# Softmax-denominator sums of the last attention batches divided among the Pool, Vector and Tensor engines

A Trainium2 kernel in raw Bass, reviewed for correctness before it was run.

## The reference

~~~python
import numpy as np
import jax
import jax.numpy as jnp
def _softmax(x, axis=-1):
    return jax.nn.softmax(x, axis=axis)
def _gelu(x):
    return jax.nn.gelu(x, approximate=True)
def _silu(x):
    return jax.nn.silu(x)
def _sigmoid(x):
    return jax.nn.sigmoid(x)
def _layernorm(x, axis=-1, eps=1e-05):
    m = jnp.mean(x, axis=axis, keepdims=True)
    v = jnp.var(x, axis=axis, keepdims=True)
    return (x - m) / jnp.sqrt(v + eps)
def _scatter_add(tgt, idx, src, axis=0):
    return tgt.at[idx].add(src)
def _segment_sum(src, seg, n):
    return jax.ops.segment_sum(src, seg, n)
kernel_name = 'mk_decoder_preln_d1_seqx_r8_e9bd60'
def setup_inputs(seed: int=0):
    np.random.seed(seed)
    _w = jnp.asarray
    def _rec_inputs():
        import jax
        import jax.numpy as jnp
        _rk = jax.random.key(seed)
        x = -0.0003929 + 0.9999 * jax.random.normal(jax.random.fold_in(_rk, 1), (16, 56, 512), jnp.float32)
        _lenS = 56 - jax.random.randint(jax.random.fold_in(_rk, 7), (16,), 0, max(1, 56 // 4) + 1, jnp.int32)
        _lenS2 = 1500 - jax.random.randint(jax.random.fold_in(_rk, 8), (16,), 0, max(1, 1500 // 4) + 1, jnp.int32)
        _ctx_4096P = jax.random.normal(jax.random.fold_in(_rk, 11), (16, 16, 512), jnp.float32)
        _ctx_4096c = jax.random.dirichlet(jax.random.fold_in(_rk, 511), 0.3 * jnp.ones((16,), jnp.float32), (16, 1500))
        _ctx_4096t = jnp.einsum('bsk,bkd->bsd', _ctx_4096c, _ctx_4096P)
        _ctx_4096t = _ctx_4096t * jax.lax.rsqrt(jnp.mean(jnp.square(_ctx_4096t)) + 1e-12) * 0.953939
        ctx_4096 = 2.81802e-05 + 1.00001 * (_ctx_4096t + 0.3 * jax.random.normal(jax.random.fold_in(_rk, 611), (16, 1500, 512), jnp.float32))
        return (x, ctx_4096)
    x, ctx_4096 = _rec_inputs()
    def _L0_attn_setup():
        import jax, jax.numpy as jnp
        import numpy as np
        B, S, D = (2, 256, 512)
        NH, NKV = (32, 8)
        HD = D // NH
        NREP = NH // NKV
        SCALE = HD ** (-0.5)
        key = jax.random.key(seed)
        kx, kq, kk, kv, ko = jax.random.split(key, 5)
        s = 0.02
        return {'x': jax.random.normal(kx, (B, S, D), dtype=jnp.float32), 'wq': jax.random.normal(kq, (D, NH * HD), dtype=jnp.float32) * s, 'wk': jax.random.normal(kk, (D, NKV * HD), dtype=jnp.float32) * s, 'wv': jax.random.normal(kv, (D, NKV * HD), dtype=jnp.float32) * s, 'wo': jax.random.normal(ko, (NH * HD, D), dtype=jnp.float32) * s}
    _L0_attn_all = _L0_attn_setup()
    _L0_attn_in = {k: v for k, v in _L0_attn_all.items() if k in ('wq', 'wk', 'wv', 'wo')}
    del _L0_attn_all
    def _L0_xattn_setup():
        import jax, jax.numpy as jnp
        import numpy as np
        B, N, NKV = (2, 256, 256)
        E = 512
        H = 16
        HD = E // H
        LQ = E // 8
        LKV = E // 16
        key = jax.random.key(seed)
        ks = jax.random.split(key, 6)
        Q = jax.random.normal(ks[0], (B, N, E), dtype=jnp.float32)
        K = jax.random.normal(ks[1], (B, NKV, E), dtype=jnp.float32)
        Wq_d = jax.random.normal(ks[2], (E, LQ), dtype=jnp.float32) / np.sqrt(E)
        W_qk = jax.random.normal(ks[3], (LQ, H * LKV), dtype=jnp.float32) / np.sqrt(LQ)
        Wkv_d = jax.random.normal(ks[4], (E, LKV), dtype=jnp.float32) / np.sqrt(E)
        Wv_u = jax.random.normal(ks[5], (LKV, H * HD), dtype=jnp.float32) / np.sqrt(LKV)
        return {'Q': Q, 'K': K, 'Wq_d': Wq_d, 'W_qk': W_qk, 'Wkv_d': Wkv_d, 'Wv_u': Wv_u}
    _L0_xattn_all = _L0_xattn_setup()
    _L0_xattn_in = {k: v for k, v in _L0_xattn_all.items() if k in ('Wq_d', 'W_qk', 'Wkv_d', 'Wv_u')}
    del _L0_xattn_all
    def _L0_ffn_setup():
        import jax, jax.numpy as jnp
        import numpy as np
        B, T, D_IN, D_OUT = (8, 256, 512, 512)
        N_LORAS, RANK = (16, 32)
        SCALING = 1.0
        key = jax.random.key(seed)
        ks = jax.random.split(key, 8)
        std = 1.0 / D_IN ** 0.5
        x = jax.random.normal(ks[0], (B, T, D_IN), dtype=jnp.float32)
        idx = jax.random.randint(ks[1], (B,), 0, N_LORAS)
        gate = jax.nn.one_hot(idx, N_LORAS, dtype=jnp.float32)
        kernel = jax.random.normal(ks[2], (D_IN, D_OUT), dtype=jnp.float32) * std
        bias = jnp.zeros((D_OUT,), dtype=jnp.float32)
        lora_A = jax.random.normal(ks[3], (N_LORAS, RANK, D_IN), dtype=jnp.float32) * std
        lora_B = jax.random.normal(ks[4], (N_LORAS, D_OUT, RANK), dtype=jnp.float32) * 0.01
        lora_A_shared = jax.random.normal(ks[5], (RANK, D_IN), dtype=jnp.float32) * std
        lora_B_shared = jax.random.normal(ks[6], (D_OUT, RANK), dtype=jnp.float32) * 0.01
        return {'x': x, 'gate': gate, 'kernel': kernel, 'bias': bias, 'lora_A': lora_A, 'lora_B': lora_B, 'lora_A_shared': lora_A_shared, 'lora_B_shared': lora_B_shared}
    _L0_ffn_all = _L0_ffn_setup()
    _L0_ffn_in = {k: v for k, v in _L0_ffn_all.items() if k in ('gate', 'kernel', 'bias', 'lora_A', 'lora_B', 'lora_A_shared', 'lora_B_shared')}
    del _L0_ffn_all
    return {'x': x, 'ctx_4096': ctx_4096, 'L0_attn_wq': _L0_attn_in['wq'], 'L0_attn_wk': _L0_attn_in['wk'], 'L0_attn_wv': _L0_attn_in['wv'], 'L0_attn_wo': _L0_attn_in['wo'], 'L0_xattn_Wq_d': _L0_xattn_in['Wq_d'], 'L0_xattn_W_qk': _L0_xattn_in['W_qk'], 'L0_xattn_Wkv_d': _L0_xattn_in['Wkv_d'], 'L0_xattn_Wv_u': _L0_xattn_in['Wv_u'], 'L0_ffn_gate': _L0_ffn_in['gate'], 'L0_ffn_kernel': _L0_ffn_in['kernel'], 'L0_ffn_bias': _L0_ffn_in['bias'], 'L0_ffn_lora_A': _L0_ffn_in['lora_A'], 'L0_ffn_lora_B': _L0_ffn_in['lora_B'], 'L0_ffn_lora_A_shared': _L0_ffn_in['lora_A_shared'], 'L0_ffn_lora_B_shared': _L0_ffn_in['lora_B_shared']}
def reference(x, ctx_4096, L0_attn_wq, L0_attn_wk, L0_attn_wv, L0_attn_wo, L0_xattn_Wq_d, L0_xattn_W_qk, L0_xattn_Wkv_d, L0_xattn_Wv_u, L0_ffn_gate, L0_ffn_kernel, L0_ffn_bias, L0_ffn_lora_A, L0_ffn_lora_B, L0_ffn_lora_A_shared, L0_ffn_lora_B_shared):
    import jax
    import jax.numpy as jnp
    def _L0_attn_ref(x, wq, wk, wv, wo):
        import jax, jax.numpy as jnp
        import numpy as np
        B, S, D = (2, 256, 512)
        NH, NKV = (32, 8)
        HD = D // NH
        NREP = NH // NKV
        SCALE = HD ** (-0.5)
        b, s, _ = x.shape
        q = (x @ wq).reshape(b, s, NH, HD)
        k = (x @ wk).reshape(b, s, NKV, HD)
        v = (x @ wv).reshape(b, s, NKV, HD)
        k = jnp.repeat(k, NREP, axis=2)
        v = jnp.repeat(v, NREP, axis=2)
        scores = jnp.einsum('bihd,bjhd->bhij', q, k) * SCALE
        causal = jnp.tril(jnp.ones((s, s), dtype=bool))
        scores = jnp.where(causal, scores, jnp.finfo(scores.dtype).min)
        attn = jax.nn.softmax(scores, axis=-1)
        out = jnp.einsum('bhij,bjhd->bihd', attn, v)
        out = out.reshape(b, s, NH * HD)
        return out @ wo
    def _L0_xattn_ref(Q, K, Wq_d, W_qk, Wkv_d, Wv_u):
        import jax, jax.numpy as jnp
        import numpy as np
        B, N, NKV = (2, 256, 256)
        E = 512
        H = 16
        HD = E // H
        LQ = E // 8
        LKV = E // 16
        b, n, _ = Q.shape
        nkv = K.shape[1]
        C_q = Q @ Wq_d
        C_kv = K @ Wkv_d
        CqWqk = (C_q @ W_qk).reshape(b, n, H, LKV)
        scores = jnp.einsum('bnhl,bkl->bhnk', CqWqk, C_kv) / jnp.sqrt(jnp.asarray(LKV, dtype=Q.dtype))
        attn = jax.nn.softmax(scores, axis=-1)
        V_up = (C_kv @ Wv_u).reshape(b, nkv, H, HD)
        out = jnp.einsum('bhnk,bkhd->bnhd', attn, V_up)
        return out.reshape(b, n, H * HD)
    def _L0_ffn_ref(x, gate, kernel, bias, lora_A, lora_B, lora_A_shared, lora_B_shared):
        import jax, jax.numpy as jnp
        import numpy as np
        B, T, D_IN, D_OUT = (8, 256, 512, 512)
        N_LORAS, RANK = (16, 32)
        SCALING = 1.0
        base_out = jnp.matmul(x, kernel) + bias
        b = gate.shape[0]
        x_flat = x.reshape(b, -1, x.shape[-1])
        A_eff = jnp.einsum('bn,nri->bri', gate, lora_A)
        B_eff = jnp.einsum('bn,nor->bor', gate, lora_B)
        Ax = jnp.einsum('bri,bti->btr', A_eff, x_flat)
        delta_flat = jnp.einsum('bor,btr->bto', B_eff, Ax)
        Ax_s = jnp.einsum('ri,bti->btr', lora_A_shared, x_flat)
        delta_flat = delta_flat + jnp.einsum('or,btr->bto', lora_B_shared, Ax_s)
        delta = delta_flat.reshape(x.shape[:-1] + (kernel.shape[-1],))
        return base_out + (SCALING * delta).astype(base_out.dtype)
    x = x + _L0_attn_ref(_layernorm(x, axis=-1), L0_attn_wq, L0_attn_wk, L0_attn_wv, L0_attn_wo)
    x = x + _L0_xattn_ref(_layernorm(x, axis=-1), ctx_4096, L0_xattn_Wq_d, L0_xattn_W_qk, L0_xattn_Wkv_d, L0_xattn_Wv_u)
    x = x + _L0_ffn_ref(_layernorm(x, axis=-1), L0_ffn_gate, L0_ffn_kernel, L0_ffn_bias, L0_ffn_lora_A, L0_ffn_lora_B, L0_ffn_lora_A_shared, L0_ffn_lora_B_shared)
    return x
_drawn_inputs = setup_inputs
def setup_inputs(seed=0):
    import zlib
    import numpy as np
    out = dict(_drawn_inputs(seed))
    spreads = {'L0_ffn_bias': (0.0, 0.1)}
    factors = {'L0_attn_wq': 6.385, 'L0_attn_wk': 6.392}
    for name, (base, spread) in spreads.items():
        noise = np.random.default_rng([zlib.crc32(name.encode()), seed]).standard_normal(out[name].shape)
        drawn = base * np.exp(spread * noise) if base else spread * noise
        out[name] = jnp.asarray(drawn.astype(out[name].dtype))
    for name, factor in factors.items():
        out[name] = (out[name] * factor).astype(out[name].dtype)
    return out
~~~

## The kernel before

This version passed the check below.

Parts that the change does not touch are left out, as marked.

~~~python
from contextlib import ExitStack
import concourse.bass as bass
from concourse import mybir
F32 = mybir.dt.float32
F32R = mybir.dt.float32r
ALU = mybir.AluOpType
ACT = mybir.ActivationFunctionType
AX = mybir.AxisListType
B, S, D = 16, 56, 512
PAIRS = B // 2
SLOT = 64
CH = D // 128
G, R, HD = 8, 4, 16
H, L = 16, 32
LQ = D // 8
NK = 1500
KT = NK // 4
KC = 125
KG = KT // KC
HN = H * S
HALF = HN // 2
ROWT = HN // 128
KP = NK // 3
PIECES = ROWT * 3
RANK, NL = 32, 16
EPS = 1e-5
NEG = -1e30
PR = 8
STB = 2
MXB = 3
GROUPS = 2 * KG
ADDS = 4 * KG - 1
LOOP_BODIES = 2
FIRST_LOOPED, LAST_LOOPED = 1, 6
IDENT_MADE, MASKS_MADE, PADS_MADE, ALL_MADE = 2, 6, 11, 13
PIECES_IN = [3, 2, 4, 3, 0, 0, 0, 3, 4, 1, 3, 0]
STEPS = [
# ... lines 38 to 50 left out
BANK = {"Ah": (1, 0), "A": (1, 0), "CT": (1, 0), "MT": (0, 1), "T1": 1, "K": 1, "Qh": 0, "Q1": 0,
        "S0": 1, "S1": 0, "S2": 1, "S3": 0, "V": 0, "P0": 1, "P1": 0, "P2": 1, "P3": 0, "O1": 0, "Y": 1,
        "DN": 1, "Wh": 0, "W1": 0, "DT": 1, "YT": 1, "T2": 0, "CQ": 0, "H": 1, "T3": 0,
        "F1": 0, "Fh": 1, "F2": 1}
def steps_of(i, g):
    if i == PAIRS:
        for name in LAST_STEPS.get(g, []):
            yield name, PAIRS - 1
        return
    done = sum(PIECES_IN[g // GROUPS * GROUPS:g + 1])
    done += sum(w for h in range(g // GROUPS * GROUPS, g) for name, w in STEPS[h] if name == "M")
    for name, w in STEPS[g]:
        if name == "M":
            if 2 * i + g // GROUPS < B:
                yield name, range(done, done + w)
            done += w
            continue
        n = {"n": i + 1, "f": i - 1, "a": 2 * i + 1, "b": 2 * i + 2, "m": 2 * i, "o": 2 * i + 1}[w]
        if 0 <= n < (PAIRS if w in "nf" else B):
            yield name, n
LAST_STEPS = {6: ["XC"], 7: ["DN", "Y"], 8: ["DT"], 9: ["YT", "N2"], 10: ["T3"], 11: ["F1", "Fh", "F2"]}
def pieces_within(g):
    done = sum(PIECES_IN[g // GROUPS * GROUPS:g])
    done += sum(w for h in range(g // GROUPS * GROUPS, g) for name, w in STEPS[h] if name == "M")
    return range(done, done + PIECES_IN[g])
def decoder_layer(nc, x, ctx_t, wq, wk, wv, wo, wq_d, w_qk, wkv_d, wv_u, gate_t, kern, bias,
                  lora_a, lora_b, lora_as, lora_bs, out):
    with ExitStack() as stack:
        rates = {}
        def sb(name, shape, dt=F32):
            return stack.enter_context(nc.sbuf_tensor(name, shape, dt))
        def bank(name):
            return stack.enter_context(nc.psum_tensor(name, [128, 512], F32))
        def sem(name, per_pair):
            s = stack.enter_context(nc.semaphore(name))
            rates[s.name] = per_pair * LOOP_BODIES
            return s
        ctx_sb = sb("ctx_sb", [128, 2, CH, NK])
        wq_sb = sb("wq_sb", [128, CH, D])
        wk_sb = sb("wk_sb", [128, CH, 128])
# ... lines 91 to 99 left out
        c_st = sb("c_st", [98, 4, NK], F32R)
        c_nat = sb("c_nat", [KC, 4, KG, 128])
        q_st = sb("q_st", [98, 2, 2, HN], F32R)
        q_hl = sb("q_hl", [128, 2, 2, HN // 4], F32R)
        p_ring = sb("p_ring", [KC, PR, HALF])
        acc = sb("acc", [KC, 2, H, 128])
        ox = sb("ox", [128, H, 2, S])
        p1 = sb("p1", [128, R * G, SLOT])
        p1t = sb("p1t", [128, G // 2, R, 128])
        x_sb = sb("x_sb", [128, 2, D])
# ... lines 110 to 142 left out
        lora_raw = [spare[:, 0:2048], spare[:, 2048:4096]]
        lora_eff = [p_ring[0:64, :, :].rearrange("p a b -> p (a b)"),
                    acc[0:64, :, :, :].rearrange("p a h s -> p (a h s)")]
        st_ps = [bank(f"st_ps{n}") for n in range(STB)]
        mx_ps = [bank(f"mx_ps{n}") for n in range(MXB)]
        pv_ps = bank("pv_ps")
        mi_ps = [bank(f"mi_ps{n}") for n in range(2)]
        a_eff = nc.dram_tensor("a_eff", [PAIRS, D, RANK], F32).ap()
        b_eff = nc.dram_tensor("b_eff", [PAIRS, RANK, D], F32).ap()
# ... lines 152 to 166 left out
        m_in = [sem(f"m_in{n}", 32) for n in range(2)]
        q_in = [sem(f"q_in{n}", 0) for n in range(2)]
        for s in q_in:
            rates[s.name] = 16 * 12
        y_out = sem("y_out", 32)
        pool_c = sem("pool_c", 0)
        dve_c = sem("dve_c", 0)
        lora_ps = sem("lora_ps", 0)
        lora_sb = sem("lora_sb", 0)
        ln = [sem("ln0", 3), sem("ln1", 4), sem("ln2", 5)]
        ln_eps = [sem(f"ln_eps{n}", 1) for n in range(3)]
        x3_base = sem("x3_base", 1)
        ln_pow = [sem(f"ln_pow{n}", 1) for n in range(3)]
        st_done = sem("st_done", 48)
        exp_done = sem("exp_done", 48)
        pv_done = sem("pv_done", 12)
        ox_sb = sem("ox_sb", 4)
        acc_done = sem("acc_done", 4 * ADDS)
        mx_done = sem("mx_done", 2 * PIECES)
        red_done = sem("red_done", 2 * PIECES)
        nm_step = sem("nm_step", 2 * 3)
        ps = {}
        for name in BANK:
            if name[-1] == "h":
                continue
            ps[name] = sem("ps_" + name, 2 if name in ("A", "CT", "MT") else 1)
        t1_sb = sem("t1_sb", 1)
        k_sb = sem("k_sb", 2)
        v_sb = sem("v_sb", 4)
        q1_sb = sem("q1_sb", 1)
        s1_sb = sem("s1_sb", 4)
        soft = sem("soft", 4)
        soft_e = sem("soft_e", 2)
        soft_n = sem("soft_n", 6)
        pt_sb = sem("pt_sb", 4)
        o1_sb = sem("o1_sb", 1)
        t2_sb = sem("t2_sb", 1)
# ... lines 204 to 217 left out
        def step_bank(name, n):
            if n == PAIRS - 1 and name in ("DN", "DT"):
                return mx_ps[int(name == "DT")]
            b = BANK[name]
            return mi_ps[b[n % 2] if isinstance(b, tuple) else b]
        def lora_bank(q):
            return [*st_ps, *mx_ps, pv_ps][q % 6]
        block = stack.enter_context(nc.Block())
        def counter(at):
# ... lines 227 to 240 left out
        def _(sp):
# ... lines 242 to 248 left out
            def load_x(n):
                if n >= 2:
                    sp.wait_ge(ln[1], due(ln[1], 4 * (n - 2) + 1))
                for h in range(2):
                    dma(x_sb[h * SLOT:h * SLOT + S, n % 2, :], x[pair_index(n), h]).then_inc(x_in[n % 2], 16)
            def load_ctx(b):
                if b >= 2:
# ... lines 256 to 286 left out
            def store_y(n):
                sp.wait_ge(f2_sb, due(f2_sb, n + 1))
                for h in range(2):
                    dma(out[pair_index(n), h], x3n[h * SLOT:h * SLOT + S, :]).then_inc(y_out, 16)
            sp.wait_ge(dve_c, due(dve_c, 1))
            load_x(0)
# ... lines 293 to 304 left out
            for half in range(2):
                dma(wqk_sb[half * LQ:(half + 1) * LQ, :], w_qk).then_inc(w_cross, 16)
            for t in range(4):
                dma(wvu_sb[t * L:(t + 1) * L, :], wv_u).then_inc(w_cross, 16)
# ... lines 309 to 336 left out
            run_bodies(sp, at, body)
            sp.wait_ge(y_out, due(y_out, 32 * PAIRS + 16))
        @block.tensor
        def _(pe):
# ... lines 341 to 343 left out
            def four_transposes(bank_, src):
                for c in range(4):
                    last = pe.transpose(bank_[:, c * 128:(c + 1) * 128], src[:, c * 128:(c + 1) * 128], ident[:, :])
                return last
            def queries(o, heads):
                for r in heads:
                    for c in range(CH):
                        last = mm(o[:, r * 128:(r + 1) * 128], wq_sb[:, c, r * 128:(r + 1) * 128],
                                  xnt[:, c, :], start=(c == 0), stop=(c == CH - 1))
                return last
            def latents(o, slot, chunks):
                for c in chunks:
                    for t in range(4):
# ... lines 357 to 359 left out
            def step(name, n, i=0, g=0):
# ... lines 361 to 424 left out
                elif name == "CQ":
                    pe.wait_ge(t2_sb, due(t2_sb, n + 1))
                    for c in range(CH // 2):
                        for half in range(2):
                            k = half * (CH // 2) + c
                            last = mm(o[half * LQ:(half + 1) * LQ, 0:128], wqd_sb[:, k, :], xnt[:, k, :],
                                      start=(c == 0), stop=(c == CH // 2 - 1))
                elif name == "H":
# ... lines 433 to 435 left out
                    for j in range(4):
                        for t in range(4):
                            head = 4 * t + j
                            last = mm(o[t * L:(t + 1) * L, j * 2 * S:(j + 1) * 2 * S],
                                      wqk_sb[:, head * L:(head + 1) * L],
                                      cqt[:, :].rearrange("p (b s) -> p b s", b=2)[:, :, 0:S], start=True, stop=True)
                elif name == "Ah":
                    if n % 2 == 0 and n:
                        pe.wait_ge(s1_sb, due(s1_sb, 2 * n + 3))
                    pe.wait_ge(ctx_in[slot], due(ctx_in[slot], 16 * (n // 2 + 1)))
                    latents(o, slot, (0, 1))
                    return
                elif name == "A":
                    last = latents(o, slot, (2, 3))
                elif name == "CT":
                    pe.wait_ge(a_f, due(a_f, n + 1))
                    for k in range(KG):
                        last = pe.transpose(o[0:KC, k * 128:(k + 1) * 128], ct_f[:, k * KC:(k + 1) * KC], ident[:, :])
                elif name == "MT":
                    if n % 2 == 0 and n + 2 < B:
                        pe.wait_ge(s1_sb, due(s1_sb, 2 * n + 8))
                    if n == B - 2:
                        pe.wait_ge(ct_sb, due(ct_sb, B))
                    if n % 2 and n + 1 < B:
                        pe.wait_ge(qh_lo, due(qh_lo, n // 2 + 2))
                    pe.wait_ge(nm_step, due(nm_step, 3 * n + 3))
                    last = pe.transpose(o[0:2 * ROWT, 0:128],
                                        nm_hl[:, :, :].rearrange("p a j -> p (a j)").bitcast(F32), ident[:, :])
                elif name == "Y":
                    if n + 2 >= PAIRS:
                        pe.wait_ge(f2_sb, due(f2_sb, n))
                    pe.wait_ge(ox_sb, due(ox_sb, 4 * n + 4))
                    for h in range(H):
                        t, q = h % 4, h // 4
                        last = mm(o[t * 32:(t + 1) * 32, q * 2 * S:(q + 1) * 2 * S], wvu_sb[:, h * L:(h + 1) * L],
                                  ox[:, h, :, :].rearrange("p b s -> p (b s)"), start=True, stop=True)
                elif name == "DN" and n == PAIRS - 1:
                    pe.wait_ge(acc_done, due(acc_done, 2 * ADDS * (B - 1)))
                    for t in range(4):
                        last = mm(o[t * L:(t + 1) * L, :].rearrange("p (q b s) -> p q b s", q=4, b=2)[:, :, 0, 0:S],
                                  ones[0:KC, :], acc[:, slot, t:H:4, 0:S], start=True, stop=True)
                elif name == "DN":
                    pe.wait_ge(yu_sb, due(yu_sb, n + 1))
                    pe.wait_ge(acc_done, due(acc_done, 4 * ADDS * (n + 1)))
                    for t in range(4):
                        last = mm(o[t * L:(t + 1) * L, :], ones[0:KC, :], acc[:, slot, t:H:4, :], start=True, stop=True)
                elif name == "DT":
                    pe.wait_ge(dn_sb, due(dn_sb, n + 1))
                    last = four_transposes(o, den)
                elif name == "YT":
                    pe.wait_ge(r_sb, due(r_sb, n + 1))
                    pe.wait_ge(yu_sb, due(yu_sb, n + 1))
                    last = four_transposes(o, y_t[:, :, :].rearrange("p q s -> p (q s)"))
                elif name == "T3":
                    if n + 2 == PAIRS:
                        pe.wait_ge(mt_sb, due(mt_sb, B - 1))
                    pe.wait_ge(ln[2], due(ln[2], 5 * n + 5))
                    last = four_transposes(o, x3n)
                elif name == "F1":
                    pe.wait_ge(t3_sb, due(t3_sb, n + 1))
                    pe.wait_ge(ab_in, due(ab_in, 32 * (n + 1)))
                    for c in range(CH):
                        last = mm(o[0:2 * RANK, 0:128], a_sb[:, c, :], xnt[:, c, :],
                                  start=(c == 0), stop=(c == CH - 1))
                elif name == "Fh":
                    if 2 * n + 3 < B:
                        pe.wait_ge(mt_sb, due(mt_sb, 2 * n + 4))
                    for c in range(CH // 2):
                        mm(o[:, :], xnt[:, c, :], kern_sb[:, c, :], start=(c == 0), stop=False)
                    return
                elif name == "F2":
                    for c in range(CH // 2, CH):
                        mm(o[:, :], xnt[:, c, :], kern_sb[:, c, :], start=False, stop=False)
                    pe.wait_ge(f1_sb, due(f1_sb, n + 1))
                    last = mm(o[:, :], ax_t[:, :], b_sb[:, :], start=False, stop=True)
                last.then_inc(ps[name], 1)
            def scores(b, g, t):
                unit = b * 24 + g * 4 + t
                half, k = g // KG, g % KG
                if g == 0 and t == 0:
                    pe.wait_ge(m_in[b % 2], due(m_in[b % 2], 32 * (b // 2 + 1)))
                if unit >= STB:
                    pe.wait_ge(exp_done, due(exp_done, unit - STB + 1))
                mm(st_ps[unit % STB][0:KC, 0:HALF], c_st[:, b % 4, t * KT + k * KC:t * KT + (k + 1) * KC],
                   q_st[:, b // 2 % 2, b % 2, half * HALF:(half + 1) * HALF],
                   start=True, stop=True).then_inc(st_done, 1)
            def sums(b, g):
                half, k = g // KG, g % KG
                pe.wait_ge(exp_done, due(exp_done, b * 24 + g * 4 + 4))
                if g == 0:
                    pe.wait_ge(ct_sb, due(ct_sb, b + 1))
                if k == 0 and b * 2 + half:
                    pe.wait_ge(ox_sb, due(ox_sb, b * 2 + half))
                for t in range(4):
                    unit = b * 24 + g * 4 + t
                    last = mm(pv_ps[t * L:(t + 1) * L, 0:HALF], c_nat[:, b % 4, k, t * L:(t + 1) * L],
                              p_ring[:, unit % PR, :], start=(k == 0), stop=(k == KG - 1))
                last.then_inc(pv_done, 1)
            def last_counts(g):
                b, half, k = B - 1, g // KG, g % KG
                pe.wait_ge(exp_done, due(exp_done, b * 24 + g * 4 + 4))
                if g == 0:
                    pe.wait_ge(red_done, due(red_done, B * PIECES))
                for u in range(4):
                    ring = p_ring[:, (b * 24 + g * 4 + u) % PR, :].rearrange("p (q t s) -> p t q s", q=2, t=4)
                    for t in range(4):
                        cells = mx_ps[0][t * L:(t + 1) * L, :].rearrange("p (q b s) -> p q b s", q=4, b=2)
                        mm(cells[:, half * 2:half * 2 + 2, 1, 0:S], ones[0:KC, :], ring[:, t, :, :],
                           start=(k == 0 and u == 0), stop=(k == KG - 1 and u == 3))
            def maxima(b, p):
                j, k = p // 3, p % 3
                if p == 0:
                    pe.wait_ge(cst_in[b % 4], due(cst_in[b % 4], 16 * 12 * (b // 4 + 1)))
                    pe.wait_ge(q_in[b // 2 % 2], due(q_in[b // 2 % 2], 16 * 12 * (b // 4 + 1)))
                if b * PIECES + p >= MXB:
                    pe.wait_ge(red_done, due(red_done, b * PIECES + p - MXB + 1))
                mm(mx_ps[(b * PIECES + p) % MXB][:, 0:KP], q_st[0:96, b // 2 % 2, b % 2, j * 128:(j + 1) * 128],
                   c_st[0:96, b % 4, k * KP:(k + 1) * KP], start=True, stop=True).then_inc(mx_done, 1)
            def lora_factors(since, until):
                pe.wait_ge(raw_in, due(raw_in, 16 * 3))
                pe.wait_ge(dve_c, due(dve_c, 4))
                for q in range(since, until):
                    if q >= 6:
                        pe.wait_ge(lora_sb, due(lora_sb, q - 5))
                    mm(lora_bank(q)[0:64, :], gkron[:, :, :].rearrange("p i e -> p (i e)"),
                       lora_raw[q // 4][:, q % 4 * 512:(q % 4 + 1) * 512], start=True, stop=True)\
                        .then_inc(lora_ps, 1)
            pe.wait_ge(pool_c, due(pool_c, IDENT_MADE))
# ... lines 564 to 580 left out
            pe.wait_ge(pool_c, due(pool_c, PADS_MADE))
            for name in ("CQ", "H"):
                step(name, 0)
            pe.wait_ge(w_ffn, due(w_ffn, 16 * 3))
            pe.wait_ge(y_out, due(y_out, 16))
            pe.wait_ge(lora_sb, due(lora_sb, 8))
            pe.wait_ge(pool_c, due(pool_c, ALL_MADE))
            def body(i):
                for g in range(2 * GROUPS):
                    part, gg = g // GROUPS, g % GROUPS
                    bs, bm = 2 * i - 1 + part, 2 * i + part
                    todo = pieces_within(g) if bm < B else []
                    bl, gl = (bs, gg - 1) if gg else (bs - 1, GROUPS - 1)
                    for t in range(4):
                        if 0 <= bs < B:
                            scores(bs, gg, t)
                        for p in todo[t:t + 1]:
                            maxima(bm, p)
                        if t == 1 and bl == B - 1:
                            last_counts(gl)
                        if t == 1 and 0 <= bl < B:
                            sums(bl, gl)
                    for name, n in steps_of(i, g):
                        step(name, n, i, g)
            run_bodies(pe, at, body)
        @block.scalar
        def _(act):
            at = [None]
            due = counter(at)
            def copy(dst, src, scale=1.0):
                return act.activation(dst, src, ACT.Copy, scale=scale)
            def step(name, n, i=0, g=0):
                if name == "XC":
                    act.wait_ge(ln[1], due(ln[1], 4 * n + 4))
                    if n + 2 >= PAIRS:
                        act.wait_ge(f2_sb, due(f2_sb, n))
                    copy(x3[:, :], x2_sb[:, n % 2, :]).then_inc(x3_base, 1)
                    return
                if name not in ("T1", "V", "Q1", "P0", "P1", "P2", "P3", "SE0", "SE1", "O1", "T2", "CQ", "H", "A",
                                "CT", "MT", "Y", "DN", "T3", "F1"):
                    return
                if name in ("SE0", "SE1"):
                    k = int(name[2])
                    rows = p1[:, k * 2 * G:(k + 1) * 2 * G, 0:S]
                    act.wait_ge(soft, due(soft, 4 * n + 2 * k + 2))
                    act.activation(rows, rows, ACT.Exp).then_inc(soft_e, 1)
                    return
                o = step_bank(name, n)
                act.wait_ge(ps[name], due(ps[name], n + 1))
                if name == "T1":
                    copy(xnt[:, :, :].rearrange("p c s -> p (c s)"), o[:, :]).then_inc(t1_sb, 1)
                elif name == "V":
                    for b in range(2):
                        for h in range(2):
                            src = o[b * SLOT:(b + 1) * SLOT, 0:128].rearrange("p (g e d) -> p g e d", g=4, e=2)
                            copy(vhat[h * 64:(h + 1) * 64, b, :, h * HD:(h + 1) * HD], src[:, :, h, :])\
                                .then_inc(v_sb, 1)
# ... lines 638 to 649 left out
                elif name == "H":
                    if n >= 2:
                        act.wait_ge(st_done, due(st_done, 24 * (2 * n - 2)))
                    if n:
                        act.wait_ge(q_in[(n - 1) % 2], due(q_in[(n - 1) % 2], 16 * 12 * ((n - 1) // 2 + 1)))
                    copy(q_hl[:, 0, :, :].rearrange("p b (j s) -> p b j s", s=S),
                         o[:, 0:448].rearrange("p (j b s) -> p b j s", j=4, b=2)).then_inc(qh_hi, 1)
                elif name == "A":
                    if n:
                        act.wait_ge(a_lo, due(a_lo, n))
                    copy(ct_f[:, :], o[:, 0:KT]).then_inc(a_f, 1)
                elif name == "CT":
                    copy(c_nat[:, n % 4, :, :].rearrange("p k l -> p (k l)"), o[0:KC, 0:KG * 128])\
                        .then_inc(ct_sb, 1)
                elif name == "MT":
                    if n:
                        act.wait_ge(m_in[(n - 1) % 2], due(m_in[(n - 1) % 2], 32 * ((n - 1) // 2 + 1)))
                    copy(m_t[:, :], o[0:2 * ROWT, 0:128]).then_inc(mt_sb, 1)
                elif name == "Y":
                    copy(y_t[:, :, :].rearrange("p q (b s) -> p q b s", b=2)[:, :, :, 0:S],
                         o[:, 0:448].rearrange("p (q b s) -> p q b s", q=4, b=2)).then_inc(yu_sb, 1)
                elif name == "DN":
                    copy(den[:, :].rearrange("p (q b s) -> p q b s", q=4, b=2)[:, :, :, 0:S],
                         o[:, :].rearrange("p (q b s) -> p q b s", q=4, b=2)[:, :, :, 0:S]).then_inc(dn_sb, 1)
                elif name == "T3":
                    copy(xnt[:, :, :].rearrange("p c s -> p (c s)"), o[:, :]).then_inc(t3_sb, 1)
                elif name == "F1":
                    copy(ax_t[0:2 * RANK, :], o[0:2 * RANK, 0:128]).then_inc(f1_sb, 1)
            def exponentials(b, g):
                half = g // KG
                for t in range(4):
                    unit = b * 24 + g * 4 + t
                    act.wait_ge(st_done, due(st_done, unit + 1))
                    old = unit - PR
                    if old >= 0:
                        act.wait_ge(pv_done, due(pv_done, old // 4 + 1))
                        if old < (B - 1) * 24:
                            act.wait_ge(acc_done, due(acc_done, old // 12 * ADDS + max(old % 12, 1)))
                    act.activation(p_ring[:, unit % PR, :], st_ps[unit % STB][0:KC, 0:HALF], ACT.Exp,
                                   scale=float(L) ** -0.5).then_inc(exp_done, 1)
            def out_of_sums(b, half):
                act.wait_ge(pv_done, due(pv_done, b * 6 + half * KG + KG))
                if b % 2 == 0 and half == 0 and b:
                    act.wait_ge(ps["Y"], due(ps["Y"], b // 2))
                copy(ox[:, half * 8:half * 8 + 8, b % 2, :],
                     pv_ps[:, 0:HALF].rearrange("p (h s) -> p h s", h=8)).then_inc(ox_sb, 1)
            act.wait_ge(dve_c, due(dve_c, 2))
            def lora_out(since, until):
                for q in range(since, until):
                    act.wait_ge(lora_ps, due(lora_ps, q + 1))
                    copy(lora_eff[q // 4][:, q % 4 * 512:(q % 4 + 1) * 512], lora_bank(q)[0:64, :])\
                        .then_inc(lora_sb, 1)
            for name in ("T1", "Q1", "SE0", "SE1", "A", "V", "CT"):
                step(name, 0)
            lora_out(0, 6)
            for name in ("P0", "P1", "P2", "P3", "O1"):
                step(name, 0)
            lora_out(6, 8)
            act.wait_ge(lora_sb, due(lora_sb, 8))
            for k, dst in enumerate((a_eff, b_eff)):
                act.dma_start(dst.rearrange("i (e f) r -> (i e) (f r)", e=8), lora_eff[k][:, 0:2048])\
                    .then_inc(eff_out, 16)
            for name in ("T2", "CQ", "H"):
                step(name, 0)
            act.wait_ge(eff_out, due(eff_out, 32))
            def body(i):
                for g in range(2 * GROUPS):
                    part, gg = g // GROUPS, g % GROUPS
                    bs = 2 * i - 1 + part
                    if 0 <= bs < B:
                        exponentials(bs, gg)
                    bl, gl = (bs, gg - 1) if gg else (bs - 1, GROUPS - 1)
                    if 0 <= bl < B and gl % KG == KG - 1:
                        out_of_sums(bl, gl // KG)
                    for name, n in steps_of(i, g):
                        step(name, n, i, g)
            run_bodies(act, at, body)
        @block.vector
        def _(ve):
            at = [None]
            due = counter(at)
            def statistics(which, n, src):
# ... lines 732 to 736 left out
                ve.bn_aggr(mv[:, which, :], stats[:, which, 0:6]).then_inc(s, 1)
            def normalise(which, n, src, dst):
                ve.wait_ge(ln_pow[which], due(ln_pow[which], n + 1))
                ve.tensor_scalar(dst, src, mv[:, which, 0:1], rstd[:, which, 1:2], ALU.subtract, ALU.mult)\
                    .then_inc(ln[which], 1)
            def step(name, n, i=0, g=0):
# ... lines 743 to 747 left out
                if name == "L0":
                    ve.wait_ge(x_in[slot], due(x_in[slot], 32 * (n // 2 + 1)))
                    statistics(0, n, x_sb[:, slot, :])
                elif name == "N0":
# ... lines 752 to 785 left out
                elif name == "W1":
                    if n >= 2:
                        ve.wait_ge(x3_base, due(x3_base, n - 1))
                    ve.tensor_tensor(x2_sb[:, slot, :], o[:, :], x_sb[:, slot, :], ALU.add).then_inc(ln[1], 1)
                    ve.wait_ge(ln[1], due(ln[1], 4 * n + 1))
                    statistics(1, n, x2_sb[:, slot, :])
                elif name == "H":
                    ve.wait_ge(qh_hi, due(qh_hi, n + 1))
# ... lines 794 to 799 left out
                elif name == "YT":
# ... lines 801 to 806 left out
                    ve.wait_ge(x3_base, due(x3_base, n + 1))
                    ve.tensor_tensor(x3[:, :], x3n[:, :], x3[:, :], ALU.add).then_inc(ln[2], 1)
                    ve.wait_ge(ln[2], due(ln[2], 5 * n + 2))
                    statistics(2, n, x3[:, :])
                elif name == "F2":
                    ve.tensor_tensor(x3n[:, :], o[:, :], x3[:, :], ALU.add).then_inc(f2_sb, 1)
            def softmax(n, k):
                rows = p1[:, k * 2 * G:(k + 1) * 2 * G, 0:S]
                most = sm[:, 0, k * 2 * G:(k + 1) * 2 * G]
                ve.wait_ge(s1_sb, due(s1_sb, 4 * n + 2 * k + 2))
                ve.tensor_reduce(most, rows, AX.X, ALU.max).then_inc(soft, 1)
                ve.wait_ge(soft, due(soft, 4 * n + 2 * k + 1))
                ve.tensor_tensor(rows, rows, most.unsqueeze(2).to_broadcast([128, 2 * G, S]), ALU.subtract)\
                    .then_inc(soft, 1)
            def softmax_end(n, k):
                rows = p1[:, k * 2 * G:(k + 1) * 2 * G, 0:S]
                total, inverse = (sm[:, j, k * 2 * G:(k + 1) * 2 * G] for j in (1, 2))
                ve.wait_ge(soft_e, due(soft_e, 2 * n + k + 1))
                ve.tensor_reduce(total, rows, AX.X, ALU.add).then_inc(soft_n, 1)
                ve.wait_ge(soft_n, due(soft_n, 6 * n + 3 * k + 1))
                ve.reciprocal(inverse, total).then_inc(soft_n, 1)
                ve.wait_ge(soft_n, due(soft_n, 6 * n + 3 * k + 2))
                ve.tensor_tensor(rows, rows, inverse.unsqueeze(2).to_broadcast([128, 2 * G, S]), ALU.mult)\
                    .then_inc(soft_n, 1)
            def reduce_piece(b, p):
                unit = b * PIECES + p
                ve.wait_ge(mx_done, due(mx_done, unit + 1))
                ve.tensor_reduce(mx_p[:, p:p + 1], mx_ps[unit % MXB][:, 0:KP], AX.X, ALU.max).then_inc(red_done, 1)
            def negated_maxima(b):
                ve.wait_ge(red_done, due(red_done, (b + 1) * PIECES))
                ve.tensor_reduce(nm[:, :], mx_p[:, :].rearrange("p (j k) -> p j k", k=3), AX.X, ALU.max, negate=True)\
                    .then_inc(nm_step, 1)
                ve.wait_ge(nm_step, due(nm_step, 3 * b + 1))
                if b:
                    ve.wait_ge(ps["MT"], due(ps["MT"], b))
                ve.tensor_copy(nm_hl[:, 0, :], nm[:, :]).then_inc(nm_step, 1)
                ve.wait_ge(nm_step, due(nm_step, 3 * b + 2))
                ve.tensor_tensor(nm_hl[:, 1, :], nm[:, :], nm_hl[:, 0, :].bitcast(F32), ALU.subtract)\
                    .then_inc(nm_step, 1)
            ve.memset(x_sb[:, :, :], 0.0).then_inc(dve_c, 1)
            ve.memset(vhat[:, :, :, :], 0.0)
            ve.memset(eps_col[:, :], EPS)
            ve.memset(minus_half[:, :], -0.5).then_inc(dve_c, 1)
            step("L0", 0)
            step("N0", 0)
            ve.wait_ge(pool_c, due(pool_c, IDENT_MADE))
            ve.tensor_reduce(gmask[:, :], ident[:, :].rearrange("p (g d) -> p g d", d=HD), AX.X, ALU.add)
            ve.tensor_reduce(e8[:, :], ident[:, :].rearrange("p (a e) -> p e a", e=8), AX.X, ALU.add)\
                .then_inc(dve_c, 1)
            ve.wait_ge(dve_c, due(dve_c, 3))
            step("K", 0)
            ve.wait_ge(pool_c, due(pool_c, MASKS_MADE))
            for name in ("S0", "S1", "S2", "S3"):
                step(name, 0)
            ve.wait_ge(raw_in, due(raw_in, 16 * 3))
            ve.tensor_tensor(gkron[:, :, :], g8[:, :].unsqueeze(2).to_broadcast([128, PAIRS, 8]),
                             e8[:, :].unsqueeze(1).to_broadcast([128, PAIRS, 8]), ALU.mult).then_inc(dve_c, 1)
            for name in ("SM0", "SM1", "SN0", "SN1", "AS"):
                step(name, 0)
            for name in ("W1", "N1", "H"):
                step(name, 0)
            def body(i):
                for g in range(2 * GROUPS):
                    part, gg = g // GROUPS, g % GROUPS
                    bm = 2 * i + part
                    if bm < B:
                        for p in pieces_within(g):
                            reduce_piece(bm, p)
                    for name, n in steps_of(i, g):
                        step(name, n, i, g)
            run_bodies(ve, at, body)
        @block.gpsimd
        def _(po):
            at = [None]
            due = counter(at)
            def add_up(b, half, since=1, until=ADDS):
                if 0 <= b < B:
                    base = (b * 2 + half) * ADDS
                    dst = acc[:, b // 2 % 2, half * 8:(half + 1) * 8, b % 2 * SLOT:b % 2 * SLOT + S]
                for k in range(since, until + 1):
                    if 0 <= b < B:
                        unit = (b * 2 + half) * 12 + k
                        po.wait_ge(exp_done, due(exp_done, unit + 1))
                        if k == 1:
                            first = p_ring[:, (unit - 1) % PR, :].rearrange("p (h s) -> p h s", s=S)
                        else:
                            po.wait_ge(acc_done, due(acc_done, base + k - 1))
                            first = dst
                        po.tensor_tensor(dst, first, p_ring[:, unit % PR, :].rearrange("p (h s) -> p h s", s=S),
                                         ALU.add).then_inc(acc_done, 1)
            def power(which, n):
                if not 0 <= n < PAIRS:
                    return
                po.wait_ge(ln[which], due(ln[which], (3 * n + 2, 4 * n + 3, 5 * n + 4)[which]))
                po.tensor_tensor(rstd[:, which, 0:1], mv[:, which, 1:2], eps_col[:, :], ALU.add)\
                    .then_inc(ln_eps[which], 1)
                po.wait_ge(ln_eps[which], due(ln_eps[which], n + 1))
# ... lines 904 to 911 left out
            make(po.affine_select(out=ident[:, :], in_=ident[:, :], compare_op=ALU.not_equal, fill=1.0,
                                  base=0, pattern=[[-1, 128]], channel_multiplier=1))
            assert made[0] == IDENT_MADE
            po.wait_ge(dve_c, due(dve_c, 2))
            power(0, 0)
            make(po.memset(cmask[:, :], 0.0))
            for h in range(2):
                half_mask = cmask[h * SLOT:(h + 1) * SLOT, :]
                make(po.affine_select(out=half_mask, in_=half_mask, compare_op=ALU.is_ge, fill=NEG, base=0,
                                      pattern=[[-1, S]], channel_multiplier=1))
            make(po.memset(p1[:, :, S:SLOT], 0.0))
            assert made[0] == MASKS_MADE
            make(po.memset(ones[:, :], 1.0))
            make(po.memset(y_t[:, :, :], 0.0))
            make(po.memset(ax_t[64:96, :], 1.0))
# ... lines 927 to 945 left out
def kernel(**inputs):
# ... lines 947 to 971 left out
    for name, value in arrays.items():
        value = np.ascontiguousarray(value)
        feed[f"in_{name}"] = value
        ins[name] = nc.dram_tensor(f"in_{name}", value.shape, mybir.dt.from_np(value.dtype), kind="ExternalInput").ap()
    out = nc.dram_tensor("out_y", (PAIRS, 2, S, D), F32, kind="ExternalOutput").ap()
# ... lines 977 to 980 left out
~~~

## The change

The cross-attention denominators are sums over key chunks of the exponentials in `p_ring`. Pool forms them for every batch except the last, which the Tensor engine counts with matmuls by ones. Near the end, where the Vector engine has little other work, this version gives it three half-batches, `DVE_HALVES`, and leaves the Tensor engine only the half `PE_HALF`. A new semaphore `acc_dve` counts the Vector adds, and `pool_adds` and `dve_adds` turn a half-batch into the number of adds made before it, the base from which its readers' waits are counted.

~~~diff
--- before.py
+++ after.py
@@ -68,8 +68,14 @@
         n = {"n": i + 1, "f": i - 1, "a": 2 * i + 1, "b": 2 * i + 2, "m": 2 * i, "o": 2 * i + 1}[w]
         if 0 <= n < (PAIRS if w in "nf" else B):
             yield name, n
 LAST_STEPS = {6: ["XC"], 7: ["DN", "Y"], 8: ["DT"], 9: ["YT", "N2"], 10: ["T3"], 11: ["F1", "Fh", "F2"]}
+DVE_HALVES = [(B - 3, 1), (B - 2, 1), (B - 1, 0)]
+PE_HALF = (B - 1, 1)
+def pool_adds(b, half):
+    return ADDS * (b * 2 + half - sum(h < (b, half) for h in DVE_HALVES + [PE_HALF]))
+def dve_adds(b, half):
+    return ADDS * sum(h < (b, half) for h in DVE_HALVES)
 def pieces_within(g):
     done = sum(PIECES_IN[g // GROUPS * GROUPS:g])
     done += sum(w for h in range(g // GROUPS * GROUPS, g) for name, w in STEPS[h] if name == "M")
     return range(done, done + PIECES_IN[g])
@@ -181,8 +187,9 @@
         exp_done = sem("exp_done", 48)
         pv_done = sem("pv_done", 12)
         ox_sb = sem("ox_sb", 4)
         acc_done = sem("acc_done", 4 * ADDS)
+        acc_dve = sem("acc_dve", 0)
         mx_done = sem("mx_done", 2 * PIECES)
         red_done = sem("red_done", 2 * PIECES)
         nm_step = sem("nm_step", 2 * 3)
         ps = {}
@@ -469,15 +476,20 @@
                         t, q = h % 4, h // 4
                         last = mm(o[t * 32:(t + 1) * 32, q * 2 * S:(q + 1) * 2 * S], wvu_sb[:, h * L:(h + 1) * L],
                                   ox[:, h, :, :].rearrange("p b s -> p (b s)"), start=True, stop=True)
                 elif name == "DN" and n == PAIRS - 1:
-                    pe.wait_ge(acc_done, due(acc_done, 2 * ADDS * (B - 1)))
-                    for t in range(4):
-                        last = mm(o[t * L:(t + 1) * L, :].rearrange("p (q b s) -> p q b s", q=4, b=2)[:, :, 0, 0:S],
-                                  ones[0:KC, :], acc[:, slot, t:H:4, 0:S], start=True, stop=True)
+                    pe.wait_ge(acc_done, due(acc_done, pool_adds(B, 0)))
+                    pe.wait_ge(acc_dve, due(acc_dve, dve_adds(B, 0)))
+                    for b, heads in ((0, H), (1, H // 2)):
+                        for t in range(4):
+                            cells = o[t * L:(t + 1) * L, :].rearrange("p (q b s) -> p q b s", q=4, b=2)
+                            last = mm(cells[:, 0:heads // 4, b, 0:S], ones[0:KC, :],
+                                      acc[:, slot, t:heads:4, b * SLOT:b * SLOT + S], start=True, stop=True)
                 elif name == "DN":
                     pe.wait_ge(yu_sb, due(yu_sb, n + 1))
-                    pe.wait_ge(acc_done, due(acc_done, 4 * ADDS * (n + 1)))
+                    pe.wait_ge(acc_done, due(acc_done, pool_adds(2 * n + 2, 0)))
+                    if n == PAIRS - 2:
+                        pe.wait_ge(acc_dve, due(acc_dve, dve_adds(2 * n + 2, 0)))
                     for t in range(4):
                         last = mm(o[t * L:(t + 1) * L, :], ones[0:KC, :], acc[:, slot, t:H:4, :], start=True, stop=True)
                 elif name == "DT":
                     pe.wait_ge(dn_sb, due(dn_sb, n + 1))
@@ -530,12 +542,12 @@
                     unit = b * 24 + g * 4 + t
                     last = mm(pv_ps[t * L:(t + 1) * L, 0:HALF], c_nat[:, b % 4, k, t * L:(t + 1) * L],
                               p_ring[:, unit % PR, :], start=(k == 0), stop=(k == KG - 1))
                 last.then_inc(pv_done, 1)
-            def last_counts(g):
-                b, half, k = B - 1, g // KG, g % KG
+            def last_counts(b, g):
+                half, k = g // KG, g % KG
                 pe.wait_ge(exp_done, due(exp_done, b * 24 + g * 4 + 4))
-                if g == 0:
+                if k == 0:
                     pe.wait_ge(red_done, due(red_done, B * PIECES))
                 for u in range(4):
                     ring = p_ring[:, (b * 24 + g * 4 + u) % PR, :].rearrange("p (q t s) -> p t q s", q=2, t=4)
                     for t in range(4):
@@ -595,10 +607,10 @@
                         if 0 <= bs < B:
                             scores(bs, gg, t)
                         for p in todo[t:t + 1]:
                             maxima(bm, p)
-                        if t == 1 and bl == B - 1:
-                            last_counts(gl)
+                        if t == 1 and (bl, gl // KG) == PE_HALF:
+                            last_counts(bl, gl)
                         if t == 1 and 0 <= bl < B:
                             sums(bl, gl)
                     for name, n in steps_of(i, g):
                         step(name, n, i, g)
@@ -682,10 +694,13 @@
                     act.wait_ge(st_done, due(st_done, unit + 1))
                     old = unit - PR
                     if old >= 0:
                         act.wait_ge(pv_done, due(pv_done, old // 4 + 1))
-                        if old < (B - 1) * 24:
-                            act.wait_ge(acc_done, due(acc_done, old // 12 * ADDS + max(old % 12, 1)))
+                        added = (old // 24, old // 12 % 2)
+                        if added in DVE_HALVES:
+                            act.wait_ge(acc_dve, due(acc_dve, dve_adds(*added) + max(old % 12, 1)))
+                        elif added != PE_HALF:
+                            act.wait_ge(acc_done, due(acc_done, pool_adds(*added) + max(old % 12, 1)))
                     act.activation(p_ring[:, unit % PR, :], st_ps[unit % STB][0:KC, 0:HALF], ACT.Exp,
                                    scale=float(L) ** -0.5).then_inc(exp_done, 1)
             def out_of_sums(b, half):
                 act.wait_ge(pv_done, due(pv_done, b * 6 + half * KG + KG))
@@ -827,8 +842,24 @@
                 ve.reciprocal(inverse, total).then_inc(soft_n, 1)
                 ve.wait_ge(soft_n, due(soft_n, 6 * n + 3 * k + 2))
                 ve.tensor_tensor(rows, rows, inverse.unsqueeze(2).to_broadcast([128, 2 * G, S]), ALU.mult)\
                     .then_inc(soft_n, 1)
+            def add_up(b, g):
+                half = g // KG
+                dst = acc[:, b // 2 % 2, half * 8:(half + 1) * 8, b % 2 * SLOT:b % 2 * SLOT + S]
+                for t in range(4):
+                    unit = b * 24 + g * 4 + t
+                    k = unit % 12
+                    if k == 0:
+                        continue
+                    ve.wait_ge(exp_done, due(exp_done, unit + 1))
+                    if k == 1:
+                        first = p_ring[:, (unit - 1) % PR, :].rearrange("p (h s) -> p h s", s=S)
+                    else:
+                        ve.wait_ge(acc_dve, due(acc_dve, dve_adds(b, half) + k - 1))
+                        first = dst
+                    ve.tensor_tensor(dst, first, p_ring[:, unit % PR, :].rearrange("p (h s) -> p h s", s=S),
+                                     ALU.add).then_inc(acc_dve, 1)
             def reduce_piece(b, p):
                 unit = b * PIECES + p
                 ve.wait_ge(mx_done, due(mx_done, unit + 1))
                 ve.tensor_reduce(mx_p[:, p:p + 1], mx_ps[unit % MXB][:, 0:KP], AX.X, ALU.max).then_inc(red_done, 1)
@@ -873,16 +904,21 @@
                         for p in pieces_within(g):
                             reduce_piece(bm, p)
                     for name, n in steps_of(i, g):
                         step(name, n, i, g)
+                    bl, gl = (bm - 1, gg - 1) if gg else (bm - 2, GROUPS - 1)
+                    if (bl, gl // KG) in DVE_HALVES:
+                        add_up(bl, gl)
             run_bodies(ve, at, body)
         @block.gpsimd
         def _(po):
             at = [None]
             due = counter(at)
             def add_up(b, half, since=1, until=ADDS):
+                if (b, half) in DVE_HALVES:
+                    return
                 if 0 <= b < B:
-                    base = (b * 2 + half) * ADDS
+                    base = pool_adds(b, half)
                     dst = acc[:, b // 2 % 2, half * 8:(half + 1) * 8, b % 2 * SLOT:b % 2 * SLOT + S]
                 for k in range(since, until + 1):
                     if 0 <= b < B:
                         unit = (b * 2 + half) * 12 + k
~~~

## The check

The check is the build for the chip, then a run in the instruction-level simulator with its race detector on. The run must end, and the outputs must be finite and agree with the reference within bounds. The ways it can end:

A. it passes
B. a data race: two accesses to the same memory (SBUF, PSUM or DRAM) that nothing orders, a PSUM bank conflict among them
C. a semaphore race: a wait that different increments can meet, or an increment or clear that is not ordered with a wait and can change what the wait sees
D. deadlock or hang: instructions wait on each other for ever, whether the build finds the cycle, the simulator stops, or the run times out
E. NaN or inf turns up in an output or on the way
F. wrong values: finite, but they differ from the reference by more than the check allows
G. a read of memory that was never written or still holds another tile's data, or an access out of bounds
H. the build refuses the kernel: no space, an operand or instruction that the hardware rules do not allow, or a check of the builder such as low-precision accumulation
I. the chip stops the program with an error

## The review, before the run

**Where the new work falls.** The looped bodies are i = 1..6, so `bs = 2*i-1+part` stays at or below 12 there. Every special half has b ≥ 13 and is emitted only in bodies 7 and 8. The zero rate of `acc_dve` is therefore right, and the looped waits keep their old values: `pool_adds(b, half)` equals `ADDS*(2b+half)` for b ≤ 12.

**Coverage of units.** The Vector body uses `(bm - 1, gg - 1) if gg else (bm - 2, GROUPS - 1)`, and bm-1 equals bs.
- (13,1) is added in body 7 at g = 4, 5, 6.
- (14,1) is added in body 7 at g = 10, 11 and body 8 at g = 0.
- (15,0) is added in body 8 at g = 1, 2, 3. The call lies outside `if bm < B`, so body 8 does reach it.
- `last_counts` covers (15,1) in body 8 at g = 4, 5, 6, before the DN step at g = 7.

**Counts.** The Vector engine makes 33 increments. The bases are 0, 11 and 22, and `dve_adds(B, 0)` is 33. Pool makes 28 halves × 11 = 308, which equals `pool_adds(B, 0)`. For (14,0) Pool starts at 27×11, the base ACT also uses. DN of pair 6 awaits 297 and 11, both reached.

Pool's body is hidden. The old ACT code had no add wait for batch 15's ring reuse, and that version passed, so Pool cannot have been adding batch 15.

**`p_ring` reuse.** ACT overwrites a unit eight later. At b=14, gg=0 the old units are (13,1), k = 4..7, and `dve_adds(*added) + max(old % 12, 1)` asks for the add that reads each. Add 1 reads units 0 and 1, hence the `max`. For `PE_HALF` no add is awaited and `pv_done` guards the slot: `last_counts` is issued before `sums` on the in-order PE, as before.

**`acc`.** The previous user of each region is b-4. Pool's adds there reached ACT through `acc_done` and reach Vector through `exp_done`. The old DN read precedes later scores on PE, so it too is ordered through `st_done` and `exp_done`, the path Pool relied on. (15,0) interleaves columns with Pool's (14,0), but exponentials of batch 14 at g = 2..4 already awaited those adds. Each half starts with an overwrite at k=1, so nothing stale is added.

**Vector read-after-write.** The Trainium skill's VectorE page warns that consecutive operations alone do not make this safe. Here each k ≥ 2 waits `acc_dve` at base + k - 1.

**Deadlock.** This is the place that deserves the least trust, since Vector now gates ACT. Exponentials at group j need adds of group j-2, made in Vector iteration j-1. That iteration's steps need PE and ACT work of j-1 or earlier, and ACT runs its exponentials ahead of its steps.

A cycle would need a Vector step at body 7, g = 4..6 that waits on a Pool `power` placed behind the adds of (14,0). In body 7 only `power(2, 6)` is live. N2 follows Y, DN, DT and YT, and Y needs `out_of_sums` at g = 6, so (13,1) is almost certainly added by then. DN needs the add at g = 6; the hidden `STEPS` must not place DN there ahead of something Vector needs in the same group. DN already follows the copy of Y (`yu_sb`), and `LAST_STEPS` has it at 7.

**PSUM.** DN of pair 7 and `last_counts` share `mx_ps[0]`. The PSUM page says a starting matmul clears written bits over bank and quadrant, not data. Accumulation of (15,1) has finished by g = 6, so the `start=True` matmuls at g = 7 keep its sums. The `red_done` wait moved to `k == 0` of half 1, still ahead of the first write to the bank.

**Shapes and layout.** b=0 writes q 0:4 from heads `t:16:4`; b=1 writes q 0:2 from `t:8:4`, columns 64..119. `last_counts` fills q 2:4, b=1. Together they cover everything the `den` copy reads. Both Vector inputs start at partition 0 with shape [125, 8, 56].

**Numerics.** The adds are still fp32; for (13,1) and (14,1) only the engine differs.

Chances: A 88%, B 3%, C 1%, D 5%, E 0.5%, F 1%, G 0.5%, H 0.5%, I 0.5%.

Forecast: A

## The result

The version passed the check. It also gave the right result on a Trainium2 chip.

## An earlier try

An earlier version of this change deadlocked:

~~~text
DeadlockException: Deadlock detected!
simulate(): machine quiescent with 12 timeline(s) still parked — deadlock:
  core 0 I-2754: parked on SemWait { wait: SyncWait { sync_type: semaphore, id: 139, ant_name: Some("acc_done"), wait_mode: sem_ge_imm, wait_value: Some(319), wait_reg: None }, receive_overhead_ns: 12 }
  core 0 I-401: parked on SemWait { wait: SyncWait { sync_type: semaphore, id: 195, ant_name: Some("f2_sb"), wait_mode: sem_ge_imm, wait_value: Some(8), wait_reg: None }, receive_overhead_ns: 0 }
  core 0 I-4312: parked on SemWait { wait: SyncWait { sync_type: semaphore, id: 161, ant_name: Some("ps_DN"), wait_mode: sem_ge_imm, wait_value: Some(8), wait_reg: None }, receive_overhead_ns: 8 }
  core 0 I-4314: parked on DeviceAcquire { device: Engine { engine: Activation, component: WAIT_STAGE }, role: OTHER, parts: DeviceParts { mask: 65535, mode: 0 } }
  core 0 I-4316: parked on DeviceAcquire { device: Engine { engine: Activation, component: WAIT_STAGE }, role: OTHER, parts: DeviceParts { mask: 65535, mode: 0 } }
  core 0 I-4318: parked on DeviceAcquire { device: Engine { engine: Activation, component: WAIT_STAGE }, role: OTHER, parts: DeviceParts { mask: 65535, mode: 0 } }
[cut]
~~~

From that version to this one:

~~~diff
--- before.py
+++ after.py
@@ -66,19 +66,19 @@
             done += w
             continue
         n = {"n": i + 1, "f": i - 1, "a": 2 * i + 1, "b": 2 * i + 2, "m": 2 * i, "o": 2 * i + 1}[w]
         if 0 <= n < (PAIRS if w in "nf" else B):
             yield name, n
 LAST_STEPS = {6: ["XC"], 7: ["DN", "Y"], 8: ["DT"], 9: ["YT", "N2"], 10: ["T3"], 11: ["F1", "Fh", "F2"]}
 DVE_HALVES = [(B - 3, 1), (B - 2, 1), (B - 1, 0)]
 PE_HALF = (B - 1, 1)
 def pool_adds(b, half):
-    return ADDS * (b * 2 + half - sum(h < (b, half) for h in DVE_HALVES))
+    return ADDS * (b * 2 + half - sum(h < (b, half) for h in DVE_HALVES + [PE_HALF]))
 def dve_adds(b, half):
     return ADDS * sum(h < (b, half) for h in DVE_HALVES)
 def pieces_within(g):
     done = sum(PIECES_IN[g // GROUPS * GROUPS:g])
     done += sum(w for h in range(g // GROUPS * GROUPS, g) for name, w in STEPS[h] if name == "M")
     return range(done, done + PIECES_IN[g])
 def decoder_layer(nc, x, ctx_t, wq, wk, wv, wo, wq_d, w_qk, wkv_d, wv_u, gate_t, kern, bias,
                   lora_a, lora_b, lora_as, lora_bs, out):
     with ExitStack() as stack:
~~~

## Why

**The end count of `acc_done`.** The earlier try decides this place. Without `PE_HALF`, `pool_adds(B, 0)` was 11 × (32 − 3) = 319. Only the last denominator step asks for that value, through `pe.wait_ge(acc_done, due(acc_done, pool_adds(B, 0)))`.

Of the halves left to it, Pool's last is (14,0). The Tensor engine's DN step comes later, in the last body. ACT's copy of that step's result comes after it, and the store behind `f2_sb` comes last.

The parked waits fit that order: `acc_done` at 319, `ps_DN` at 8, `f2_sb` at 8. Nobody held the 319; the increments ended below it. It was a count with no producer, not a ring of waits.

The correction subtracts (15,1), which the Tensor engine counts, and the wait becomes 11 × 28 = 308. It changes nothing else. `h < (b, half)` is true for h = (15,1) only at (16,0), so Pool's bases and ACT's waits have the same numbers in both versions. The two runs bracket Pool's total: 319 is never reached and 308 is.

**Reuse of `p_ring`.** ACT rewrites a unit's slot eight units later. The Vector halves are held by `act.wait_ge(acc_dve, due(acc_dve, dve_adds(*added) + max(old % 12, 1)))`, with bases 0, 11 and 22. The `max` matters because add 1 reads units 0 and 1. With a plain `old % 12`, unit 0 could be overwritten before it was added (not run).

For (15,1) no add is awaited. `last_counts(bl, gl)` stands before `sums(bl, gl)`, and only `sums` raises `pv_done`, on which ACT waits. With the two calls swapped, `pv_done` would no longer cover the counting matmuls (not run).

**The running sum in `acc`.** Each Vector add with k ≥ 2 first meets `ve.wait_ge(acc_dve, due(acc_dve, dve_adds(b, half) + k - 1))`. The add with k = 1 overwrites the region, so nothing left by batch b−4 enters the sum.

**Loop trips.** The scores and sums of the looped bodies 1 to 6 reach batch 12 at most, and the first Vector half is (13,1). So `sem("acc_dve", 0)` has the right rate, and `pool_adds` equals the old formula there. A Vector half of batches 1 to 12 would fall wholly or partly inside the loop, where a zero rate would not advance the waits (not run).

**The shared bank `mx_ps[0]`.** `last_counts` accumulates (15,1) in groups 4 to 6 of the last body. DN writes the same bank in group 7. Its starting matmuls clear written bits and leave the finished sums, and the columns do not overlap: head groups `q` 0:2 of batch 15 and 0:4 of batch 14, against `q` 2:4 of batch 15. On the chip, DN placed between the first and the last of the counts would clear bits in mid-group, and later partial sums would overwrite (not run).

**Vector holding up ACT.** Vector's adds now gate ACT's exponentials, which could have formed a cycle with Vector's own steps. The passing run shows that none forms in the simulator.

**What stays open.** The Pool body and the entries of `STEPS` are left out, so the schedule argument rests on the run. One passing run does not show how much room the schedule has, nor whether the new division is faster.

## On a chip

The version also gave the right result on a Trainium2 chip, so correctness there is shown for that run, though nothing shown says how many runs were made. Speed remains open: by the Trainium skill's page "SBUF — State Buffer", a Vector instruction with two SBUF inputs contends with a Pool instruction that reads SBUF, which can occur where the Vector adds overlap Pool's, and no timing is shown.

## The review in hindsight

The forecast was right. The deciding step was the count: "Pool makes 28 halves × 11 = 308, which equals `pool_adds(B, 0)`." That is the number the earlier try got wrong, with 319. The review reached Pool's total without the Pool body, from the absence of any add wait for batch 15 in the old ACT code. The earlier deadlock confirms the inference.

It also placed the three Vector halves group by group, including the last one in the body where `bm < B` is false.

One thing was left unclosed. On the possible cycle between Vector and ACT it says "(13,1) is almost certainly added by then" and leans on where the hidden `STEPS` place DN. It said so openly and kept 5% for a deadlock, which is fair for lines left out. It put the least trust in that cycle, while the place where the earlier try failed was the plain end count, which it had checked and closed.

## What to carry to other kernels

When work counted by one semaphore is divided among engines, recompute the final awaited total from what each engine still increments, with every part moved elsewhere left out, including parts moved by an earlier change. A formula can be right at every intermediate base and wrong only at the end, as 319 against 308 was here. Then check that whatever overwrites a reused buffer waits, directly or through a chain of other engines' waits, on a semaphore that the engine now doing the reading raises after its reads.
